# A change to a kernel

A Trainium2 kernel in raw Bass. Each change is traced through the code before it is run; then its result is given, and at the end why.

## The inputs

From the reference program:

~~~python
kernel_name = 'mk_flamingo_gated_d1_seqx_r4_fe80a8'
~~~

The reference program's inputs, by name, type and shape:

~~~text
x: float32 [32, 112, 256]
ctx_1024: float32 [32, 375, 256]
mask_BxS2_bk0: bool [32, 375]
g_xattn: float32 [1]
g_ffn: float32 [1]
L0_xattn_kv_gate: float32 []
L0_xattn_gamma_media: float32 [256]
L0_xattn_beta_media: float32 [256]
L0_xattn_gamma_lat: float32 [256]
L0_xattn_beta_lat: float32 [256]
L0_xattn_Wq: float32 [256, 512]
L0_xattn_Wk: float32 [256, 512]
L0_xattn_Wv: float32 [256, 512]
L0_xattn_Wout: float32 [512, 256]
L0_ffn_conf_w: float32 [8, 256]
L0_ffn_conf_b: float32 [8]
L0_ffn_gate_w: float32 [8, 1024, 256]
L0_ffn_up_w: float32 [8, 1024, 256]
L0_ffn_down_w: float32 [8, 256, 1024]
L0_ffn_wealth: float32 [8]
~~~

## The kernel

This version passes the check below. Parts that the changes do not touch are left out, as marked.

~~~python
from contextlib import ExitStack
import concourse.bass as bass
from concourse import mybir
F32 = mybir.dt.float32
F32R = mybir.dt.float32r
F16 = mybir.dt.float16
I32 = mybir.dt.int32
U8 = mybir.dt.uint8
ALU = mybir.AluOpType
ACT = mybir.ActivationFunctionType
AX = mybir.AxisListType
P = 128
B, S, D = 32, 112, 256
SC = 375
CJ, CP = 3, 125
KD = D // P
H, DH = 8, 64
INNER = H * DH
MB = INNER // P
NK = SC + S + 1
QC = NK
TC = NK + S
KC = 4
KR = NK // KC
E, I = 8, 1024
IB = I // P
SCALE = DH ** -0.5
EPS = 1e-5
NEG = -1e30
PQ, PZ, PK, PV_, NPIECE = 0, 2, 4, 4 + MB, 4 + MB + KC
PRO = 2 + NPIECE
QB = MB // 2
SLOT_PIECES = {0: [PQ, PQ + 1], 2: [PK, PK + 1], 3: [PK + 2], 4: [PK + 3, PV_], 5: [PV_ + 1], 6: [PV_ + 2], 7: [PV_ + 3]}
SLOTS = 3
LN_MAX = D ** 0.5
TOP = 2.0 ** 14
P_TOP = 2.0 ** 12
TOK = B * S
PAIRS = B // 2
PADT = -(-(2 * S + P - 1) // P)
CAP = TOK + PADT * P - 2 * S
NT = (2 * TOK + E * (P - 1)) // P
XROWS = E * CAP + P
XW = D + 2
WCOL = 3 * KD * I
WG, WU, WD = 0, KD * I, 2 * KD * I
WPB = B // E
WCH = WCOL // WPB
AHEAD = 4
assert AHEAD * P * E <= 2 * (TOK - 2 * S)
WLD, WAHEAD = 8, 2
ORDER = (0, 2, 3, 1, 4, 5, 6, 7)
RCHAIN = 26
CHOOSE_AT = {2: (2, 2, 1), 3: (2, 2, 1), 4: (2, 1, 1)}
def build(nc, x, ctxt, mask, scal, lnw, wqkv, wout, confw, confbw, wffn, out):
    xs = nc.dram_tensor("routed_rows", (XROWS, XW), F32).ap()
    wsp = nc.dram_tensor("split_experts", (E, P, 2, WCOL), F32).ap()
    ctx = ExitStack()
    with ctx:
        def sem(name):
            return ctx.enter_context(nc.semaphore(name))
        def sb(name, shape, dt, stack=ctx):
            return stack.enter_context(nc.sbuf_tensor(name, shape, dt))
        def psum(name, shape, stack):
            return stack.enter_context(nc.psum_tensor(name, shape, F32))
# ... lines 66 to 71 left out
        before = sb("before", [1, E, E], F32)
# ... lines 73 to 127 left out
        zT = sb("zT", [P, KD, TC], F32, pa)
        wr = sb("wr", [P, 4, KD * INNER], F32, pa)
        wparts = sb("wparts", [P, 2, WCH], F32R, pa)
        kT[1] = sb("kT1", [P, 2, MB, NK], F16, pa)
# ... lines 132 to 156 left out
        bn = sb("bn", [P, 4, 6], F32, pa)
# ... lines 158 to 161 left out
        z = sb("z", [P, 4, D], F32, pa)
        ms = [sb(f"ms{i}", [S, NK], F32, pa) for i in range(2)]
        nmax = [sb(f"nmax{i}", [S, H], F32, pa) for i in range(2)]
        pr = [sb(f"pr{i}", [S, NK], F32, pa) for i in range(2)]
        rsum = [sb(f"rsum{i}", [S, H], F32, pa) for i in range(2)]
        pT = [sb(f"pT{i}", [KR, 2, KC, P], F16, pa) for i in range(2)]
        rinv = sb("rinv", [S, H], F32, pa)
        ao = sb("ao", [S, INNER], F32, pa)
        aoT = sb("aoT", [P, 2, MB, S], F16, pa)
        bn1 = sb("bn1", [S, 6], F32, pa)
        mv1 = sb("mv1", [S, 2], F32, pa)
        rs1 = sb("rs1", [S, 2], F32, pa)
        z2 = [sb(f"z2_{i}", [S, D], F32, pa) for i in range(2)]
        z2T = sb("z2T", [P, KD, S], F32, pa)
        wstage = wr[:, :, :].rearrange("p a c -> p (a c)")[:, 0:WCH]
        wsq = ws[:, :, :, :].rearrange("p h i c -> p (h i c)").bitcast(F32).rearrange("p (i c) -> p i c", i=4)
        pp = ExitStack()
        simP = [psum(f"simP{i}", [P, 512], pp) for i in range(2)]
        ptP = [psum(f"ptP{i}", [P, KC, P], pp) for i in range(2)]
        oP = psum("oP", [P, INNER], pp)
        fP = [psum(f"fP{i}", [P, 512], pp) for i in range(2)]
        tP = psum("tP", [P, 512], pp)
        aoT_P = tP[:, 0:MB * S].rearrange("p (m s) -> p m s", m=MB)
        y_P = tP[0:S, 0:D]
        z2T_P = tP[:, D:D + KD * S].rearrange("p (k s) -> p k s", k=KD)
        lg_P = tP[0:S, 480:480 + E]
        rank_P = ptP[1][0:S, 0, S:P]
        tot_P = ptP[1][0:S, 1, S:S + E]
        pp.close()
        pa.close()
        pb = ExitStack()
        W2 = sb("W2", [P, SLOTS, 2, WCOL], F32R, pb)
        xT = [sb(f"xT{i}", [P, 2, KD, P], F32R, pb) for i in range(2)]
        sg = [sb(f"sg{i}", [P, 512], F32, pb) for i in range(2)]
        act_h = [sb(f"act_h{i}", [P, 512], F32, pb) for i in range(2)]
        aT = [[sb(f"aT{t}{i}", [P, 2, IB // 2, P], F32R, pb) for i in range(2)] for t in range(2)]
        ysb = [sb(f"ysb{i}", [P, D], F32, pb) for i in range(2)]
        ppb = ExitStack()
        gP = [psum(f"gP{i}", [P, 512], ppb) for i in range(2)]
        uP = [psum(f"uP{i}", [P, 512], ppb) for i in range(2)]
        aP = [psum(f"aP{i}", [P, IB // 2, P], ppb) for i in range(2)]
        xP = psum("xP", [P, KD, P], ppb)
        yP = psum("yP", [P, D], ppb)
        ppb.close()
        pb.close()
        s_carry = sem("s_carry")
        s_wld, s_cld, s_const, s_ident, s_pad0 = sem("s_wld"), sem("s_cld"), sem("s_const"), sem("s_ident"), sem("s_pad0")
        s_squares, s_lnkv, s_bound, s_small, s_sch, s_fit = sem("s_squares"), sem("s_lnkv"), sem("s_bound"), sem("s_small"), sem("s_sch"), sem("s_fit")
        s_wsplit, s_wready, s_gate, s_dconst = sem("s_wsplit"), sem("s_wready"), sem("s_gate"), sem("s_dconst")
        s_xc = [sem(f"s_xc{i}") for i in range(2)]
        s_mask = [sem(f"s_mask{i}") for i in range(2)]
        s_xres = [sem(f"s_xres{i}") for i in range(2)]
        s_x1st = [sem(f"s_x1st{i}") for i in range(2)]
        s_bn, s_mv, s_rch, s_rstd, s_z = sem("s_bn"), sem("s_mv"), sem("s_rch"), sem("s_rstd"), sem("s_z")
        s_piece, s_phi, s_plo = sem("s_piece"), sem("s_phi"), sem("s_plo")
        s_zhi, s_zsplit, s_madd = sem("s_zhi"), sem("s_zsplit"), sem("s_madd")
        s_sim, s_max, s_exp, s_pt = sem("s_sim"), sem("s_max"), sem("s_exp"), sem("s_pt")
        s_pthi, s_ptlo, s_pv = sem("s_pthi"), sem("s_ptlo"), sem("s_pv")
        s_rinv, s_ao, s_aot, s_aohi, s_aolo, s_y, s_x1 = [sem(n) for n in (
            "s_rinv", "s_ao", "s_aot", "s_aohi", "s_aolo", "s_y", "s_x1")]
        s_bn1, s_mv1, s_rch1, s_rs1, s_z2, s_z2t, s_z2c, s_logit, s_lg = [sem(n) for n in (
            "s_bn1", "s_mv1", "s_rch1", "s_rs1", "s_z2", "s_z2t", "s_z2c", "s_logit", "s_lg")]
        s_rexp, s_route, s_oh, s_gexp, s_rank, s_slots, s_zcopy, s_scat = [sem(n) for n in (
            "s_rexp", "s_route", "s_oh", "s_gexp", "s_rank", "s_slots", "s_zcopy", "s_scat")]
        s_wst, s_whi, s_wlo, s_wput = sem("s_wst"), sem("s_whi"), sem("s_wlo"), sem("s_wput")
        s_order, s_padr, s_tab, s_tabch, s_padw = [sem(n) for n in ("s_order", "s_padr", "s_tab", "s_tabch", "s_padw")]
        s_wld2 = [sem(f"s_wld2_{i}") for i in range(WAHEAD)]
        s_xt = [sem(f"s_xt{i}") for i in range(4)]
        s_xtp, s_xthi, s_xtlo, s_gu, s_silu, s_act = [sem(n) for n in (
            "s_xtp", "s_xthi", "s_xtlo", "s_gu", "s_silu", "s_act")]
        s_at, s_athi, s_atlo, s_down, s_yw, s_add = [sem(n) for n in (
            "s_at", "s_athi", "s_atlo", "s_down", "s_yw", "s_add")]
        def need(eng, semaphore, count):
            if not isinstance(count, int) or count > 0:
                eng.wait_ge(semaphore, count)
        def apart(eng):
            eng.sem_inc(s_carry, 1)
        def holds(b, lo, hi):
            return lo <= b <= hi if isinstance(b, int) else True
        def seq(b, n):
            if isinstance(b, int) and b > B - 3 and n >= PK:
                n -= KD
            return b * NPIECE + (PRO + n)
        def zseq(b, k):
            return k if isinstance(b, int) and b == 0 else seq(b - 2, PZ + k)
        block = ctx.enter_context(nc.Block())
        @block.sync
        def _(sp):
            def load_rows(b, p):
                need(sp, s_z, b - 1)
                apart(sp)
                bb = bass.ds(b, 1)
                sp.dma_start(xc[p][:, :, :], ctxt[bb, :, :].rearrange("a (p j) d -> (a p) j d", j=CJ)).then_inc(s_xc[p], 16)
                sp.dma_start(xl[p][:, :], x[bb, :, :].rearrange("a s d -> (a s) d")).then_inc(s_xc[p], 16)
            def load_mask(b, p):
                need(sp, s_madd, b - 1)
                apart(sp)
                sp.dma_start(mraw[p][:, :], mask[bass.ds(b, 1), :].to_broadcast([S, SC])).then_inc(s_mask[p], 16)
            def load_residual(b, p):
                need(sp, s_x1, b - 1)
                apart(sp)
                sp.dma_start(xres[p][:, :], x[bass.ds(b, 1), :, :].rearrange("a s d -> (a s) d")).then_inc(s_xres[p], 16)
            def store_x1(b, p):
                sp.wait_ge(s_x1, b + 1)
                apart(sp)
                sp.dma_start(out[bass.ds(b * S, S), :], x1[p][:, :]).then_inc(s_x1st[p], 16)
            def stage_weights(e, q):
                sp.wait_ge(s_wready, 2)
                need(sp, s_wlo, e * WPB + q)
                apart(sp)
                sp.dma_start(wstage, wffn[bass.ds(e, 1), :, q * WCH:(q + 1) * WCH].rearrange("a p c -> (a p) c")).then_inc(s_wst, 16)
            def put_weights(e, q):
                sp.wait_ge(s_wlo, e * WPB + q + 1)
                apart(sp)
                sp.dma_start(wsp[bass.ds(e, 1), :, :, q * WCH:(q + 1) * WCH].rearrange("a p h c -> (a p) h c"),
                             wparts[:, :, :].bitcast(F32)).then_inc(s_wput, 16)
# ... lines 278 to 334 left out
        def _(pool):
            nc.gpsimd.memset(ident[:, :], 0.0).then_inc(s_ident, 1)
            nc.gpsimd.memset(ones[:, :], 1.0).then_inc(s_ident, 1)
            nc.gpsimd.memset(minus_half[:, :], -0.5)
            for i in range(2):
# ... lines 340 to 346 left out
            nc.gpsimd.memset(counts[:, :], 0.0)
            nc.gpsimd.memset(padrows[:, :], 0.0).then_inc(s_ident, 1)
            nc.gpsimd.iota(iot[:, :], pattern=[[1, 64]], base=0, channel_multiplier=1)
            nc.gpsimd.iota(iot2[:, 0, :, :], pattern=[[1, E], [0, E]], base=0, channel_multiplier=0)
            nc.gpsimd.iota(iot2[:, 1, :, :], pattern=[[0, E], [1, E]], base=0, channel_multiplier=0).then_inc(s_ident, 1)
            pool.wait_ge(s_ident, 4)
            nc.gpsimd.affine_select(out=ident[:, :], in_=ident[:, :], compare_op=ALU.not_equal, fill=1.0,
                                    base=0, pattern=[[-1, P]], channel_multiplier=1)
            nc.gpsimd.affine_select(out=earlier[:, :], in_=ones[0:S, 0:S], compare_op=ALU.is_gt, fill=0.0,
                                    base=0, pattern=[[1, S]], channel_multiplier=-1).then_inc(s_const, 1)
            pool.wait_ge(s_dconst, 1)
            pool.dma_start(xs[E * CAP:E * CAP + P, :], padrows[:, :]).then_inc(s_pad0, 16)
            pool.dma_start(out[TOK:TOK + P, :], padrows[:, 0:D]).then_inc(s_pad0, 16)
            def rstd(b):
                chain = [0]
                def link(ins):
                    chain[0] += 1
                    ins.then_inc(s_rch, 1)
                    pool.wait_ge(s_rch, b * 7 + chain[0])
                    apart(pool)
                pool.wait_ge(s_mv, b + 1)
                need(pool, s_z, b)
                apart(pool)
                link(nc.gpsimd.tensor_scalar(rs_t[:, :], mv[:, :, 1], EPS, None, ALU.add))
                link(nc.gpsimd.tensor_tensor(rs[:, :], rs_t[:, :], minus_half[:, 0:4], ALU.pow))
                lat = rs[:, 3:4]
                link(nc.gpsimd.tensor_tensor(rs_t[:, 0:1], mv[:, 3, 1:2], lat, ALU.mult))
                link(nc.gpsimd.tensor_scalar(rs_t[:, 1:2], rs_t[:, 0:1], lat, EPS, ALU.mult, ALU.add))
                link(nc.gpsimd.tensor_tensor(rs_t[:, 2:3], rs_t[:, 1:2], minus_half[:, 0:1], ALU.pow))
                link(nc.gpsimd.tensor_tensor(lat, lat, rs_t[:, 2:3], ALU.mult))
                link(nc.gpsimd.tensor_tensor(shift[:, :], mv[:, :, 0], rs[:, :], ALU.mult))
                nc.gpsimd.tensor_scalar(shift[:, :], shift[:, :], -1.0, None, ALU.mult).then_inc(s_rstd, 1)
            def rows_lo(b, p):
                pool.wait_ge(s_zhi, b + 1)
                apart(pool)
                nc.gpsimd.tensor_tensor(zTs[p][:, 1, :, :], zT[:, :, :], zTs[p][:, 0, :, :], ALU.subtract).then_inc(s_zsplit, 1)
            def mask_bias(b, p):
                pool.wait_ge(s_mask[p], load_count(b, p, 16))
                need(pool, s_max, H * (b - 1))
                apart(pool)
                nc.gpsimd.tensor_scalar(madd[p][:, 0:SC].rearrange("q (j r) -> q j r", j=CJ),
                                        mraw[p][:, :].rearrange("q (r j) -> q j r", j=CJ),
                                        NEG, None, ALU.mult).then_inc(s_madd, 1)
# ... lines 390 to 402 left out
                apart(pool)
                nc.gpsimd.tensor_tensor(wparts[:, 1, :], wstage, wparts[:, 0, :].bitcast(F32), ALU.subtract).then_inc(s_wlo, 1)
            def scatter(pair):
                pool.wait_ge(s_slots, pair + 1)
                pool.wait_ge(s_zcopy, pair * 2 + 2)
                if isinstance(pair, int) and pair == PAIRS - 1:
                    pool.wait_ge(s_padw, 16 * E)
                    for t in range(AHEAD):
                        pool.wait_ge(s_xt[t], 16)
                apart(pool)
                for p in range(2):
                    for c in range(2):
                        pool.indirect_dma_start(xs[:, :], bass.IndirectOffsetOnAxis(ap=slot_i[:, c, p:p + 1], axis=0),
                                                zrow[:, p, c, :], None).then_inc(s_scat, 16)
            def load_count(b, p, step):
                return (b // 2 + 1) * step if isinstance(b, int) else (b - p) * (step // 2) + step
            def load_tile(t, k):
                early = isinstance(t, int) and t < AHEAD
                row = pool.value_load(first_i[0:1, t:t + 1] if early else t_row_i[0:1, t:t + 1] if isinstance(t, int) else t_row_i[0:1, bass.ds(t, 1)],
                                      min_val=0, max_val=E * CAP)
                pool.dma_start(xt[k][:, :], xs[bass.ds(row, P), :]).then_inc(s_xt[k], 16)
            def body(b, p, j=None):
                if isinstance(b, int) and B - 2 <= b < B:
                    split_weights(b)
                if holds(b, 0, B - 2):
                    mask_bias(b + 1, 1 - p)
                if holds(b, 0, B - 3):
                    rows_lo(b + 2, p)
                if holds(b, 0, B - 4):
                    rstd(b + 3)
                if holds(b, 1, B):
                    rstd1(b - 1)
                if isinstance(b, int) and b == B:
                    pool.wait_ge(s_order, 1)
                    pool.wait_ge(s_padw, 16 * E)
                    pool.wait_ge(s_scat, 64 * (PAIRS - 1))
                    for t in range(AHEAD):
                        load_tile(t, t)
                if p == 1 and holds(b, 3, B + 1):
                    scatter((b - 3) // 2 if isinstance(b, int) else j - 1)
                if holds(b, 0, B - 3):
                    need(pool, s_z2, b)
                    split_weights(b)
            rstd(0)
            pool.wait_ge(s_sch, 3)
            nc.gpsimd.tensor_tensor(small[:, :], bound[:, :], minus_half[:, 0:5], ALU.pow).then_inc(s_small, 1)
            mask_bias(0, 0)
            rows_lo(0, 0)
            rstd(1)
            rows_lo(1, 1)
            rstd(2)
            body(0, 0)
            body(1, 1)
            with pool.Fori(1, PAIRS - 2) as j:
                body(j * 2, 0, j)
                body(j * 2 + 1, 1, j)
            for b in range(B - 4, B + 2):
                body(b, b % 2)
            def add_tile(t, k):
                pool.wait_ge(s_yw, t + 1)
                apart(pool)
                pool.indirect_dma_start(out[:, :], bass.IndirectOffsetOnAxis(ap=xt[k][:, D:D + 1].bitcast(I32), axis=0),
                                        ysb[k % 2][:, :], None, compute_op=ALU.add).then_inc(s_add, 16)
            def step(t, k):
                if holds(t, 2, NT):
                    pool.wait_ge(s_add, t * 16 - 16)
                    apart(pool)
                if holds(t, AHEAD - 2, NT - 3):
                    load_tile(t + 2, (k + 2) % 4)
                if holds(t, 1, NT):
                    add_tile(t - 1, (k - 1) % 4)
            pool.wait_ge(s_tab, 1)
            pool.wait_ge(s_scat, 64 * PAIRS)
            pool.wait_ge(s_pad0, 32)
            pool.wait_ge(s_x1st[0], 16 * PAIRS)
            pool.wait_ge(s_x1st[1], 16 * PAIRS)
            for t in range(3):
                step(t, t % 4)
            with pool.Fori(0, 14) as j:
                for k in range(4):
                    step(j * 4 + (3 + k), (3 + k) % 4)
            for t in range(59, NT + 1):
                step(t, t % 4)
            pool.wait_ge(s_add, 16 * NT)
        @block.scalar
        def _(act):
            for i in range(3):
                act.dma_start(wr[:, i, :], wqkv[i, :, :]).then_inc(s_wld, 16)
            act.dma_start(wr[:, 3, :], wout[:, :]).then_inc(s_wld, 16)
            act.dma_start(scal_sb[:, :], scal[0:1, :].to_broadcast([P, 3])).then_inc(s_cld, 16)
            act.dma_start(lnv[:, :, :], lnw[:, :, :]).then_inc(s_cld, 16)
            act.dma_start(confT[:, :, :], confw[:, :, :]).then_inc(s_cld, 16)
            act.dma_start(confb[:, :, :].rearrange("p a e -> p (a e)"), confbw[0:1, :].to_broadcast([S, 2 * E])).then_inc(s_cld, 16)
            act.wait_ge(s_cld, 64)
            nc.scalar.activation(gates[:, :], scal_sb[:, 0:2], ACT.Tanh).then_inc(s_gate, 1)
            act.wait_ge(s_lnkv, 1)
            nc.scalar.activation(lnsq[:, 0:2, :], lnv[:, 0:4:2, :], ACT.Square, scale=LN_MAX, accum_out=sq[:, 4:5])
            nc.scalar.activation(lnsq[:, 2:4, :], lnv[:, 1:4:2, :], ACT.Square, accum_out=sq[:, 5:6])
            nc.scalar.activation(lnsq[:, 4, :], lnkv[:, 0, :], ACT.Square, scale=LN_MAX, accum_out=sq[:, 6:7])
            nc.scalar.activation(lnsq[:, 5, :], lnkv[:, 1, :], ACT.Square, accum_out=sq[:, 7:8])
            act.wait_ge(s_wld, 64)
            for i in range(4):
                last = nc.scalar.activation(wsq[:, i, :], wr[:, i, :], ACT.Square, accum_out=sq[:, i:i + 1])
            last.then_inc(s_squares, 1)
            def weights_hi(i):
                act.wait_ge(s_fit, 1)
                nc.scalar.activation(ws[:, 0, i, :], wr[:, i, :], ACT.Copy, scale=fit[:, i:i + 1]).then_inc(s_wsplit, 1)
            def norm_rows(b, p, part):
                if part == 0:
                    act.wait_ge(s_rstd, b + 1)
                    need(act, s_piece, 0 if isinstance(b, int) and b == 0 else zseq(b - 1, KD - 1) + 1)
                    for i in range(2):
                        nc.scalar.activation(z[0:CP, i, :], xc[p][:, i, :], ACT.Identity, bias=shift[0:CP, i:i + 1], scale=rs[0:CP, i:i + 1])
                else:
                    nc.scalar.activation(z[0:CP, 2, :], xc[p][:, 2, :], ACT.Identity, bias=shift[0:CP, 2:3], scale=rs[0:CP, 2:3])
                    nc.scalar.activation(z[0:S, 3, :], xl[p][:, :], ACT.Identity, bias=shift[0:S, 3:4], scale=rs[0:S, 3:4]).then_inc(s_z, 1)
            def rows_out(b):
                need(act, s_zsplit, b)
                if isinstance(b, int) and b == 0:
                    act.wait_ge(s_fit, 2)
                for k in range(KD):
                    act.wait_ge(s_piece, zseq(b, k) + 1)
                    nc.scalar.activation(zT[:, k, 0:SC], fP[k][:, 0:SC], ACT.Identity,
                                         bias=lnv[:, 1, k:k + 1], scale=lnv[:, 0, k:k + 1]).then_inc(s_phi, 1)
            def rows_hi(b, p):
                act.wait_ge(s_plo, zseq(b, KD - 1) + 1)
                nc.scalar.activation(zTs[p][:, 0, :, :], zT[:, :, :], ACT.Copy).then_inc(s_zhi, 1)
            def piece_hi(b, p, n):
                act.wait_ge(s_piece, seq(b - 1, n) + 1)
                src = fP[n % 2]
                if n < PZ:
                    o, i = qT[p][:, 0, n * QB:(n + 1) * QB, 0:S], src[:, 0:QB * S].rearrange("p (m s) -> p m s", m=QB)
                elif n < PV_:
                    o, i = kT[p][:, 0, n - PK, :], src[:, 0:NK]
                else:
                    o, i = v[p][:, 0, n - PV_, :], src[0:KR, 0:INNER]
                nc.scalar.activation(o, i, ACT.Copy, scale=1.0 / TOP).then_inc(s_phi, 1)
            def exps(b, p, h):
                n = b * H + h
                act.wait_ge(s_max, n + 1)
                need(act, s_pt, n - 1)
                nc.scalar.activation(pr[h % 2][:, :], ms[h % 2][:, :], ACT.Exp, bias=nmax[p][:, h:h + 1], scale=-1.0,
                                     accum_out=rsum[p][:, h:h + 1]).then_inc(s_exp, 1)
            def probs_hi(b, h):
                n = b * H + h
                act.wait_ge(s_pt, n + 1)
                need(act, s_pv, n - 1)
                nc.scalar.activation(pT[h % 2][:, 0, :, 0:S], ptP[h % 2][0:KR, :, 0:S], ACT.Copy, scale=P_TOP).then_inc(s_pthi, 1)
            def heads_out_hi(b):
                act.wait_ge(s_aot, b + 1)
                nc.scalar.activation(aoT[:, 0, :, :], aoT_P, ACT.Copy, scale=1.0 / P_TOP).then_inc(s_aohi, 1)
            def norm2_out(b):
                act.wait_ge(s_z2t, b + 1)
                nc.scalar.activation(z2T[:, :, :], z2T_P, ACT.Copy).then_inc(s_z2c, 1)
            def copy_rows(b, p, pair):
                act.wait_ge(s_z2, b + 1)
                need(act, s_scat, pair * 64)
                nc.scalar.activation(zrow[:, p, 0, 0:D], z2[p][:, :], ACT.Copy)
                nc.scalar.activation(zrow[:, p, 1, 0:D], z2[p][:, :], ACT.Copy).then_inc(s_zcopy, 1)
            def route_exps(pair):
                act.wait_ge(s_lg, pair * 2 + 2)
                nc.scalar.activation(ex[:, :, :], lg[:, :, :], ACT.Exp, scale=-1.0).then_inc(s_rexp, 1)
            def route_gap(pair):
                act.wait_ge(s_oh, pair + 1)
                nc.scalar.activation(gexp[:, :], gap[:, :], ACT.Exp).then_inc(s_gexp, 1)
            def body(b, p, last_pair=None):
                for h in range(H):
                    if h == 4 and holds(b, 1, B):
                        heads_out_hi(b - 1)
                    if holds(b, 0, B - 3):
                        if h == 1:
                            rows_out(b + 2)
                        if h == 2:
                            rows_hi(b + 2, p)
                    if holds(b, 0, B - 2):
                        for n in SLOT_PIECES.get(h, []):
                            piece_hi(b + 1, 1 - p, n)
                    if h < 2 and holds(b, 1, B):
                        probs_hi(b - 1, H - 2 + h)
                    if h >= 2 and holds(b, 0, B - 1):
                        probs_hi(b, h - 2)
                    if holds(b, 0, B - 1):
                        exps(b, p, h)
                    if h == 7 and holds(b, 1, B):
                        norm2_out(b - 1)
                    if h in (5, 6) and holds(b, 0, B - 4):
                        norm_rows(b + 3, 1 - p, h - 5)
                    if h == 5 and holds(b, 2, B + 1):
                        copy_rows(b - 2, p, (b - 2) // 2 if isinstance(b, int) else last_pair)
                    if p == 1 and holds(b, 3, B + 1):
                        pair_ = (b - 3) // 2 if isinstance(b, int) else last_pair
                        if h == 1:
                            route_exps(pair_)
                        if h == 5:
                            route_gap(pair_)
            for part in range(2):
                norm_rows(0, 0, part)
            for i in range(2):
                weights_hi(i)
            rows_out(0)
            rows_hi(0, 0)
            for i in range(2, 4):
                weights_hi(i)
            for part in range(2):
                norm_rows(1, 1, part)
            for n in range(NPIECE):
                if n == PZ:
                    rows_out(1)
                    rows_hi(1, 1)
                elif n != PZ + 1:
                    piece_hi(0, 0, n)
            for part in range(2):
                norm_rows(2, 0, part)
            body(0, 0)
            body(1, 1)
            with act.Fori(1, PAIRS - 2) as j:
                body(j * 2, 0, j - 1)
                body(j * 2 + 1, 1, j - 1)
            for b in range(B - 4, B + 2):
                body(b, b % 2)
            def tile_hi(t, q):
                act.wait_ge(s_xtp, t + 1)
                nc.scalar.activation(xT[q][:, 0, :, :], xP[:, :, :], ACT.Copy).then_inc(s_xthi, 1)
            def silu(t, i):
                act.wait_ge(s_gu, t * 2 + (i + 1))
                need(act, s_act, (t - 1) * 2 + (i + 1))
                nc.scalar.activation(sg[i][:, :], gP[i][:, :], ACT.Silu).then_inc(s_silu, 1)
            def act_hi(t, q, i):
                act.wait_ge(s_at, t * 2 + (i + 1))
                need(act, s_down, t)
                nc.scalar.activation(aT[q][i][:, 0, :, :], aP[i][:, :, :], ACT.Copy).then_inc(s_athi, 1)
            def weigh(t, k):
                act.wait_ge(s_down, t + 2)
                need(act, s_add, (t - 1) * 16)
                nc.scalar.activation(ysb[k % 2][:, :], yP[:, :], ACT.Copy, scale=xt[k][:, D + 1:D + 2]).then_inc(s_yw, 1)
            def step(t, k):
                q = k % 2
                if holds(t, 0, NT - 1):
                    silu(t, 0)
                if holds(t, 1, NT):
                    act_hi(t - 1, 1 - q, 1)
                if holds(t, 0, NT - 2):
                    tile_hi(t + 1, 1 - q)
                if holds(t, 0, NT - 1):
                    silu(t, 1)
                if holds(t, 0, NT - 1):
                    act_hi(t, q, 0)
# ... lines 650 to 660 left out
        def _(dve):
            dve.wait_ge(s_ident, 4)
            nc.vector.tensor_copy(turn[:, :], iot[0:1, :])
            nc.vector.tensor_tensor(before[:, :, :], iot2[:, 1, :, :], iot2[:, 0, :, :], ALU.is_le)
# ... lines 665 to 673 left out
            def load_count(b, p, step):
                return (b // 2 + 1) * step if isinstance(b, int) else (b - p) * (step // 2) + step
            def norm_stats(b, p):
                dve.wait_ge(s_xc[p], load_count(b, p, 32))
                for i in range(CJ):
                    nc.vector.bn_stats(bn[0:CP, i, :], xc[p][:, i, :])
                nc.vector.bn_stats(bn[0:S, 3, :], xl[p][:, :]).then_inc(s_bn, 1)
                dve.wait_ge(s_bn, b + 1)
                need(dve, s_rstd, b)
                apart(dve)
                for i in range(CJ):
                    nc.vector.bn_aggr(mv[0:CP, i, :], bn[0:CP, i, :])
                nc.vector.bn_aggr(mv[0:S, 3, :], bn[0:S, 3, :]).then_inc(s_mv, 1)
            def latents_out(b):
                need(dve, s_zsplit, b)
                for k in range(KD):
                    dve.wait_ge(s_phi, zseq(b, k) + 1)
                    src = fP[k][:, SC:SC + S]
                    nc.vector.tensor_scalar(zT[:, k, SC:SC + S], src, lnkv[:, 0, k:k + 1], lnkv[:, 1, k:k + 1], ALU.mult, ALU.add)
                    nc.vector.tensor_scalar(zT[:, k, QC:QC + S], src, lnv[:, 2, k:k + 1], lnv[:, 3, k:k + 1], ALU.mult, ALU.add).then_inc(s_plo, 1)
            def piece_lo(b, p, n):
                dve.wait_ge(s_phi, seq(b - 1, n) + 1)
                src = fP[n % 2]
                if n < PZ:
                    half = slice(n * QB, (n + 1) * QB)
                    o, hi, i = qT[p][:, 1, half, 0:S], qT[p][:, 0, half, 0:S], src[:, 0:QB * S].rearrange("p (m s) -> p m s", m=QB)
                elif n < PV_:
                    o, hi, i = kT[p][:, 1, n - PK, :], kT[p][:, 0, n - PK, :], src[:, 0:NK]
                else:
                    o, hi, i = v[p][:, 1, n - PV_, :], v[p][:, 0, n - PV_, :], src[0:KR, 0:INNER]
                nc.vector.scalar_tensor_tensor(out=o, in0=i, scalar=1.0 / TOP, in1=hi, op0=ALU.mult, op1=ALU.subtract).then_inc(s_plo, 1)
# ... lines 705 to 713 left out
            def probs_lo(b, h):
                n = b * H + h
                dve.wait_ge(s_pthi, n + 1)
                nc.vector.scalar_tensor_tensor(out=pT[h % 2][:, 1, :, 0:S], in0=ptP[h % 2][0:KR, :, 0:S], scalar=P_TOP,
                                               in1=pT[h % 2][:, 0, :, 0:S], op0=ALU.mult, op1=ALU.subtract).then_inc(s_ptlo, 1)
            def sums_inverse(b, p):
                dve.wait_ge(s_exp, b * H + H)
                nc.vector.reciprocal(rinv[:, :], rsum[p][:, :]).then_inc(s_rinv, 1)
# ... lines 722 to 727 left out
            def heads_out_lo(b):
                dve.wait_ge(s_aohi, b + 1)
                nc.vector.scalar_tensor_tensor(out=aoT[:, 1, :, :], in0=aoT_P, scalar=1.0 / P_TOP, in1=aoT[:, 0, :, :],
                                               op0=ALU.mult, op1=ALU.subtract).then_inc(s_aolo, 1)
# ... lines 732 to 743 left out
            def norm2(b, p):
                dve.wait_ge(s_rs1, b + 1)
                need(dve, s_zcopy, b - 1)
                nc.vector.tensor_scalar(z2[p][:, :], x1[p][:, :], mv1[:, 0:1], rs1[:, 1:2], ALU.subtract, ALU.mult).then_inc(s_z2, 1)
            def per_expert(ap):
                return ap.unsqueeze(1).to_broadcast([S, 2, E])
            def per_batch(ap):
                return ap.unsqueeze(2).to_broadcast([S, 2, E])
            chain = [0]
            def after_last(pair):
                need(dve, s_route, pair * RCHAIN + chain[0])
            def link(ins):
                chain[0] += 1
                ins.then_inc(s_route, 1)
# ... lines 758 to 786 left out
            def route_rank(pair):
                dve.wait_ge(s_rank, pair + 1)
                link(nc.vector.tensor_tensor(tmp[:, :, :], rank_P.rearrange("p (a e) -> p a e", a=2), per_expert(counts[:, :]), ALU.add))
                after_last(pair)
                link(nc.vector.tensor_tensor(counts[:, :], counts[:, :], tot_P, ALU.add))
# ... lines 792 to 815 left out
            def over(ap):
                return ap.unsqueeze(1).to_broadcast([1, E, E])
# ... lines 818 to 831 left out
            def pad_rows():
                tlink(nc.vector.tensor_tensor(pad_row_f[:, :], counts[0:1, :], reg_off[:, :], ALU.add))
                nc.vector.tensor_copy(pad_row_i[:, :], pad_row_f[:, :]).then_inc(s_padr, 1)
            tchain = [0]
            def tlink(ins):
                tchain[0] += 1
                ins.then_inc(s_tabch, 1)
                dve.wait_ge(s_tabch, tchain[0])
            def body(b, p, j=None):
                for h in range(H):
                    routing = p == 1 and holds(b, 3, B + 1)
                    if routing:
                        pair_ = (b - 3) // 2 if isinstance(b, int) else j - 1
                    def choose_some(point):
                        if routing and h in CHOOSE_AT:
                            done = sum(sum(CHOOSE_AT[i]) for i in CHOOSE_AT if i < h) + sum(CHOOSE_AT[h][:point])
                            for n in range(done, done + CHOOSE_AT[h][point]):
                                choose(pair_, n)
                    if h == 3 and holds(b, 1, B):
                        heads_out(b - 1, 1 - p)
                    if holds(b, 0, B - 1):
                        masked_max(b, p, h)
                    if h == 2 and holds(b, 1, B):
                        sums_inverse(b - 1, 1 - p)
                    choose_some(0)
                    if h == 1 and holds(b, 2, B + 1):
                        logits(b - 2, p, (b - 2) // 2 if isinstance(b, int) else j - 1)
                    if h == 1 and holds(b, 0, B - 3):
                        latents_out(b + 2)
                    if holds(b, 0, B - 2):
                        for n in SLOT_PIECES.get(h, []):
                            piece_lo(b + 1, 1 - p, n)
                    if h == 4 and holds(b, 1, B):
                        heads_out_lo(b - 1)
                    if h == 6 and holds(b, 1, B):
                        norm2(b - 1, 1 - p)
                    choose_some(1)
                    if h == 5 and routing:
                        if holds(b, 0, B - 1):
                            dve.wait_ge(s_pthi, b * H + (h - 1))
                        route_rank(pair_)
                    if h < 2 and holds(b, 1, B):
                        probs_lo(b - 1, H - 2 + h)
                    if h >= 2 and holds(b, 0, B - 1):
                        probs_lo(b, h - 2)
                    choose_some(2)
                    if h == 5 and isinstance(b, int) and b == B - 1:
                        order_experts()
                        pad_rows()
                    if h == 5 and holds(b, 1, B):
                        residual(b - 1, 1 - p)
                    if holds(b, 0, B - 4):
                        if h == 3:
                            norm_stats(b + 3, 1 - p)
                    if routing:
                        if h == 6:
                            route_weights(pair_)
                        if h == 7:
                            route_place(pair_)
            def logits(b, p, pair):
                dve.wait_ge(s_logit, b + 1)
                need(dve, s_rexp, pair)
                nc.vector.tensor_tensor(lg[:, p, :], lg_P, confb[:, 0, :], ALU.add).then_inc(s_lg, 1)
            norm_stats(0, 0)
            dve.wait_ge(s_cld, 64)
            nc.vector.tensor_scalar(lnkv[:, :, :], lnv[:, 2:4, :], scal_sb[:, 2:3], None, ALU.mult).then_inc(s_lnkv, 1)
            def slink(n, ins):
                ins.then_inc(s_sch, 1)
                dve.wait_ge(s_sch, n)
            def weights_lo(i):
                dve.wait_ge(s_wsplit, i + 1)
                return nc.vector.scalar_tensor_tensor(out=ws[:, 1, i, :], in0=wr[:, i, :], scalar=fit[:, i:i + 1], in1=ws[:, 0, i, :],
                                                      op0=ALU.mult, op1=ALU.subtract)
            dve.wait_ge(s_bound, 1)
            slink(1, nc.vector.tensor_reduce(bound[:, 4:5], simP[0][:, 4:8], AX.X, ALU.add))
            slink(2, nc.vector.tensor_scalar(bound[:, 4:5], bound[:, 4:5], 2.0, 1e-30, ALU.mult, ALU.max))
            slink(3, nc.vector.tensor_scalar(bound[:, 0:4], simP[0][:, 0:4], 1e-30, None, ALU.max))
            dve.wait_ge(s_small, 1)
            slink(4, nc.vector.tensor_scalar(small[:, :].bitcast(I32), small[:, :].bitcast(I32), 0x7F800000, None, ALU.bitwise_and))
            nc.vector.tensor_scalar(fit[:, :], small[:, :], TOP, None, ALU.mult).then_inc(s_fit, 1)
            dve.wait_ge(s_fit, 1)
            nc.vector.tensor_scalar(lnkv[:, :, :], lnkv[:, :, :], fit[:, 4:5], None, ALU.mult)
            nc.vector.tensor_scalar(lnv[:, :, :], lnv[:, :, :], fit[:, 4:5], None, ALU.mult).then_inc(s_fit, 1)
            slink(5, nc.vector.tensor_scalar(held[:, :], fit[:, 0:3], small[:, 4:5], None, ALU.mult))
            nc.vector.tensor_tensor(twice[:, 0:1], held[:, 0:1], held[:, 1:2], ALU.mult)
            slink(6, nc.vector.tensor_tensor(twice[:, 1:2], held[:, 2:3], fit[:, 3:4], ALU.mult))
            slink(7, nc.vector.reciprocal(undo[:, :], twice[:, :]))
            nc.vector.tensor_scalar(sim_undo[:, :], undo[:, 0:1], -SCALE, None, ALU.mult)
            dve.wait_ge(s_gate, 1)
            nc.vector.tensor_scalar(gates[:, 0:1], gates[:, 0:1], undo[:, 1:2], None, ALU.mult).then_inc(s_fit, 1)
            weights_lo(0)
            weights_lo(1).then_inc(s_wready, 1)
            dve.wait_ge(s_fit, 3)
            latents_out(0)
            weights_lo(2)
            weights_lo(3).then_inc(s_wready, 1)
            norm_stats(1, 1)
            dve.wait_ge(s_const, 1)
            for n in range(NPIECE):
                if n == PZ:
                    latents_out(1)
                elif n != PZ + 1:
                    piece_lo(0, 0, n)
            norm_stats(2, 0)
            body(0, 0)
            body(1, 1)
            with dve.Fori(1, PAIRS - 2) as j:
                body(j * 2, 0, j)
                body(j * 2 + 1, 1, j)
            for b in range(B - 4, B + 2):
                body(b, b % 2)
            def tile_lo(t, q):
                dve.wait_ge(s_xthi, t + 1)
                nc.vector.tensor_tensor(xT[q][:, 1, :, :], xP[:, :, :], xT[q][:, 0, :, :].bitcast(F32), ALU.subtract).then_inc(s_xtlo, 1)
            def gated(t, i):
                dve.wait_ge(s_silu, t * 2 + (i + 1))
                need(dve, s_at, (t - 1) * 2 + (i + 1))
                nc.vector.tensor_tensor(act_h[i][:, :], uP[i][:, :], sg[i][:, :], ALU.mult).then_inc(s_act, 1)
            def act_lo(t, q, i):
                dve.wait_ge(s_athi, t * 2 + (i + 1))
                nc.vector.tensor_tensor(aT[q][i][:, 1, :, :], aP[i][:, :, :], aT[q][i][:, 0, :, :].bitcast(F32), ALU.subtract).then_inc(s_atlo, 1)
            def step(t, k):
                q = k % 2
                if holds(t, 0, NT - 1):
                    gated(t, 0)
                if holds(t, 1, NT):
                    act_lo(t - 1, 1 - q, 1)
                if holds(t, 0, NT - 2):
                    tile_lo(t + 1, 1 - q)
                if holds(t, 0, NT - 1):
                    gated(t, 1)
                if holds(t, 0, NT - 1):
                    act_lo(t, q, 0)
            def tile_table():
                tlink(nc.vector.tensor_tensor(placed[:, :, :], at_place[:, :, :], over(counts[0:1, :]), ALU.mult))
                tlink(nc.vector.tensor_reduce(cnt_p[:, :], placed[:, :, :], AX.X, ALU.add))
                tlink(nc.vector.tensor_scalar(nt_i[:, :], cnt_p[:, :], float(P - 1), None, ALU.add))
                tlink(nc.vector.tensor_scalar(nt_i[:, :], nt_i[:, :], P.bit_length() - 1, None, ALU.arith_shift_right))
                tlink(nc.vector.tensor_copy(nt_f[:, :], nt_i[:, :]))
                tlink(nc.vector.tensor_tensor(nt_cum[:, :, :], before[:, :, :], over(nt_f[:, :]), ALU.mult))
                tlink(nc.vector.tensor_reduce(tile_end[:, :], nt_cum[:, :, :], AX.X, ALU.add))
                tlink(nc.vector.tensor_copy(tile_end_i[:, :], tile_end[:, :]))
                tlink(nc.vector.tensor_tensor(past[:, :, :], turn[:, :].unsqueeze(2).to_broadcast([1, 64, E]),
                                              tile_end[:, :].unsqueeze(1).to_broadcast([1, 64, E]), ALU.is_ge))
                tlink(nc.vector.tensor_reduce(t_exp[:, :], past[:, :, :], AX.X, ALU.add))
                tlink(nc.vector.tensor_scalar(t_exp_i[:, :], t_exp[:, :], float(E - 1), None, ALU.min))
                tlink(nc.vector.tensor_tensor(jump[:, :], region[:, 1:E + 1], region[:, 0:E], ALU.subtract))
                tlink(nc.vector.scalar_tensor_tensor(out=jump[:, :], in0=nt_f[:, :], scalar=-float(P), in1=jump[:, :], op0=ALU.mult, op1=ALU.add))
                tlink(nc.vector.tensor_tensor(past_jump[:, :, :], past[:, :, :], jump[:, :].unsqueeze(1).to_broadcast([1, 64, E]), ALU.mult))
                tlink(nc.vector.tensor_reduce(t_row[:, :], past_jump[:, :, :], AX.X, ALU.add))
# ... lines 982 to 995 left out
        def _(pe):
            PARTS = [(0, 0), (0, 1), (1, 0)]
            def product(o, lhs, rhs, blocks):
                todo = [(k, a, c) for k in range(blocks) for a, c in PARTS]
                for n, (k, a, c) in enumerate(todo):
                    last = nc.tensor.matmul(o, lhs(k, a), rhs(k, c), start=n == 0, stop=n == len(todo) - 1)
                return last
            def weight(i):
                return ws[:, :, i, :].rearrange("p h (k c) -> p h k c", k=KD)
            def bank_free(number):
                need(pe, s_phi, number - 1)
                need(pe, s_plo, number - 1)
            def rows_T(b):
                pe.wait_ge(s_z, b + 1)
                for k in range(KD):
                    bank_free(zseq(b, k))
                    for i in range(CJ):
                        nc.tensor.transpose(fP[k][:, i * CP:(i + 1) * CP], z[0:CP, i, k * P:(k + 1) * P], ident[0:CP, 0:CP])
                    nc.tensor.transpose(fP[k][:, SC:SC + S], z[0:S, 3, k * P:(k + 1) * P], ident[0:S, 0:S]).then_inc(s_piece, 1)
# ... lines 1015 to 1065 left out
            def out_proj(b):
                pe.wait_ge(s_aolo, b + 1)
                wo = ws[:, :, 3, :].rearrange("p h (m d) -> p h m d", m=MB)
                product(y_P, lambda k, a: aoT[:, a, k, :], lambda k, a: wo[:, a, k, :], MB).then_inc(s_y, 1)
            def norm2_T(b, p):
                pe.wait_ge(s_z2, b + 1)
                for k in range(KD):
                    last = nc.tensor.transpose(z2T_P[:, k, :], z2[p][:, k * P:(k + 1) * P], ident[0:S, 0:S])
                last.then_inc(s_z2t, 1)
            def confidences(b):
                pe.wait_ge(s_z2c, b + 1)
                need(pe, s_lg, b)
                for k in range(KD):
                    last = nc.tensor.matmul(lg_P, z2T[:, k, :], confT[:, k, :], start=k == 0, stop=k == KD - 1)
                last.then_inc(s_logit, 1)
            def ranks(b, pair):
                pe.wait_ge(s_oh, pair + 1)
                pe.wait_ge(s_ptlo, b * H + 2 if holds(b, 0, B - 1) else B * H)
                nc.tensor.matmul(rank_P[:, 0:E], earlier[:, :], both[:, 0, :], start=True, stop=True)
                nc.tensor.matmul(rank_P[:, E:2 * E], earlier[:, :], both[:, 1, :], start=True, stop=False)
                nc.tensor.matmul(rank_P[:, E:2 * E], ones[0:S, 0:S], both[:, 0, :], start=False, stop=True)
                nc.tensor.matmul(tot_P, ones[0:S, 0:S], both[:, 0, :], start=True, stop=False)
                nc.tensor.matmul(tot_P, ones[0:S, 0:S], both[:, 1, :], start=False, stop=True).then_inc(s_rank, 1)
            def body(b, p, pair=None):
                for h in range(H):
                    if h % 2 == 0 and holds(b, 0, B - 1):
                        sims(b, p, h)
                    if h == 4 and holds(b, 1, B):
                        heads_T(b - 1)
                    if h == 1 and holds(b, 0, B - 3):
                        rows_T(b + 2)
                    if holds(b, 0, B - 2):
                        for n in SLOT_PIECES.get(h, []):
                            piece(b + 1, 1 - p, n)
                    if h == 5 and holds(b, 1, B):
                        out_proj(b - 1)
                    if h == 7 and holds(b, 1, B):
                        norm2_T(b - 1, 1 - p)
                    if h < 2 and holds(b, 1, B):
                        probs_T(b - 1, H - 2 + h)
                    if h == 5 and p == 1 and holds(b, 3, B + 1):
                        ranks(b, (b - 3) // 2 if isinstance(b, int) else pair)
                    if h >= 2 and holds(b, 0, B - 1):
                        probs_T(b, h - 2)
                    if h < 3 and holds(b, 1, B):
                        values(b - 1, 1 - p, H - 3 + h)
                    if h >= 3 and holds(b, 0, B - 1):
                        values(b, p, h - 3)
                    if h == 0 and holds(b, 2, B + 1):
                        confidences(b - 2)
            pe.wait_ge(s_const, 1)
            rows_T(0)
            pe.wait_ge(s_squares, 1)
            nc.tensor.matmul(simP[0][:, 0:8], ones[:, :], sq[:, :], start=True, stop=True).then_inc(s_bound, 1)
            pe.wait_ge(s_wready, 1)
            for n in range(NPIECE):
                if n == PZ:
                    rows_T(1)
                elif n != PZ + 1:
                    if n == PV_:
                        pe.wait_ge(s_wready, 2)
                    piece(0, 0, n)
            body(0, 0)
            body(1, 1)
            with pe.Fori(1, PAIRS - 2) as j:
                body(j * 2, 0)
                body(j * 2 + 1, 1, j - 1)
            for b in range(B - 4, B + 2):
                body(b, b % 2)
            def tile_T(t, k):
                pe.wait_ge(s_xt[k], t // 4 * 16 + 16 if isinstance(t, int) else (t - k) * 4 + 16)
                need(pe, s_xtlo, t)
                for i in range(KD):
                    last = nc.tensor.transpose(xP[:, i, :], xt[k][:, i * P:(i + 1) * P], ident[:, :])
                last.then_inc(s_xtp, 1)
            def weights_of(slot_, a, off, n):
                return W2[:, bass.ds(slot_, 1), a, off:off + n].rearrange("p s c -> p (s c)")
            def gate_up(t, q, i, slot_):
                if i == 0:
                    pe.wait_ge(s_xtlo, t + 1)
                need(pe, s_act, (t - 1) * 2 + (i + 1))
                for o, w in ((gP[i], WG), (uP[i], WU)):
                    last = product(o[:, :], lambda k, a: xT[q][:, a, k, :],
                                   lambda k, a: weights_of(slot_, a, w + k * I + i * 512, 512), KD)
                last.then_inc(s_gu, 1)
            def act_T(t, i):
                pe.wait_ge(s_act, t * 2 + (i + 1))
                need(pe, s_atlo, (t - 1) * 2 + (i + 1))
                for m in range(IB // 2):
                    last = nc.tensor.transpose(aP[i][:, m, :], act_h[i][:, m * P:(m + 1) * P], ident[:, :])
                last.then_inc(s_at, 1)
            def down(t, q, slot_):
                pe.wait_ge(s_atlo, t * 2 + 2)
                need(pe, s_yw, t)
                product(yP[:, :], lambda k, a: aT[q][k // 4][:, a, k % 4, :],
                        lambda k, a: weights_of(slot_, a, WD + k * D, D), IB).then_inc(s_down, 1)
            def expert_of(t):
                ap = t_exp_i[0:1, t:t + 1] if isinstance(t, int) else t_exp_i[0:1, bass.ds(t, 1)]
                return pe.value_load(ap, min_val=0, max_val=E - 1)
            def weights_there(e, parts):
                for c in range(WAHEAD):
                    pe.wait_ge(s_wld2[c], e * (16 * WLD // WAHEAD) + 16 * parts // WAHEAD)
# ... lines 1168 to 1200 left out
def kernel(**inputs):
# ... lines 1202 to 1206 left out
    def blocks(w):
        r, c = w.shape[-2:]
        w = w.reshape(w.shape[:-2] + (r // P, P, c))
        return np.moveaxis(w, -3, -2).reshape(w.shape[:-3] + (P, r // P * c))
    vec = lambda name: a[name].reshape(KD, P).T
    data = {
# ... lines 1213 to 1216 left out
        "lnw": np.stack([vec("L0_xattn_" + n) for n in ("gamma_media", "beta_media", "gamma_lat", "beta_lat")], axis=1),
        "wqkv": np.stack([blocks(a["L0_xattn_W" + n]) for n in "qkv"]),
        "wout": blocks(a["L0_xattn_Wout"]),
        "confw": blocks(a["L0_ffn_conf_w"].T).reshape(P, KD, E),
        "confbw": np.concatenate([a["L0_ffn_conf_b"], a["L0_ffn_wealth"]]).reshape(1, 2 * E),
# ... lines 1222 to 1224 left out
    aps = {k: nc.dram_tensor(k, w.shape, mybir.dt.from_np(w.dtype), kind="ExternalInput").ap() for k, w in data.items()}
    out = nc.dram_tensor("out", (TOK + P, D), F32, kind="ExternalOutput").ap()
# ... lines 1227 to 1230 left out
~~~

## The check

Each version is built for the chip and then run in the instruction-level simulator with its race detector on. The run must end, and the outputs must be finite and agree with the reference within bounds. A version can fail by a data race, a semaphore race, a deadlock, NaN or inf, wrong values, a read of memory that it has not written, or a refusal by the build. The simulator fills memory that was never written with NaN and refuses most reads of bytes that still belong to an earlier tile.

## Change 1, to the kernel above

~~~diff
--- before.py
+++ after.py
@@ -205,7 +205,8 @@
         ppb.close()
         pb.close()
         s_carry = sem("s_carry")
-        s_wld, s_cld, s_const, s_ident, s_pad0 = sem("s_wld"), sem("s_cld"), sem("s_const"), sem("s_ident"), sem("s_pad0")
+        s_wld = [sem(f"s_wld{i}") for i in range(4)]
+        s_cld, s_const, s_ident, s_pad0 = sem("s_cld"), sem("s_const"), sem("s_ident"), sem("s_pad0")
         s_squares, s_lnkv, s_bound, s_small, s_sch, s_fit = sem("s_squares"), sem("s_lnkv"), sem("s_bound"), sem("s_small"), sem("s_sch"), sem("s_fit")
         s_wsplit, s_wready, s_gate, s_dconst = sem("s_wsplit"), sem("s_wready"), sem("s_gate"), sem("s_dconst")
         s_xc = [sem(f"s_xc{i}") for i in range(2)]
@@ -446,11 +447,11 @@
             rstd(0)
             pool.wait_ge(s_sch, 3)
             nc.gpsimd.tensor_tensor(small[:, :], bound[:, :], minus_half[:, 0:5], ALU.pow).then_inc(s_small, 1)
+            rstd(1)
             mask_bias(0, 0)
             rows_lo(0, 0)
-            rstd(1)
+            rstd(2)
             rows_lo(1, 1)
-            rstd(2)
             body(0, 0)
             body(1, 1)
             with pool.Fori(1, PAIRS - 2) as j:
@@ -486,13 +487,13 @@
             pool.wait_ge(s_add, 16 * NT)
         @block.scalar
         def _(act):
-            for i in range(3):
-                act.dma_start(wr[:, i, :], wqkv[i, :, :]).then_inc(s_wld, 16)
-            act.dma_start(wr[:, 3, :], wout[:, :]).then_inc(s_wld, 16)
             act.dma_start(scal_sb[:, :], scal[0:1, :].to_broadcast([P, 3])).then_inc(s_cld, 16)
             act.dma_start(lnv[:, :, :], lnw[:, :, :]).then_inc(s_cld, 16)
             act.dma_start(confT[:, :, :], confw[:, :, :]).then_inc(s_cld, 16)
             act.dma_start(confb[:, :, :].rearrange("p a e -> p (a e)"), confbw[0:1, :].to_broadcast([S, 2 * E])).then_inc(s_cld, 16)
+            for i in range(3):
+                act.dma_start(wr[:, i, :], wqkv[i, :, :]).then_inc(s_wld[i], 16)
+            act.dma_start(wr[:, 3, :], wout[:, :]).then_inc(s_wld[3], 16)
             act.wait_ge(s_cld, 64)
             nc.scalar.activation(gates[:, :], scal_sb[:, 0:2], ACT.Tanh).then_inc(s_gate, 1)
             act.wait_ge(s_lnkv, 1)
@@ -500,8 +501,8 @@
             nc.scalar.activation(lnsq[:, 2:4, :], lnv[:, 1:4:2, :], ACT.Square, accum_out=sq[:, 5:6])
             nc.scalar.activation(lnsq[:, 4, :], lnkv[:, 0, :], ACT.Square, scale=LN_MAX, accum_out=sq[:, 6:7])
             nc.scalar.activation(lnsq[:, 5, :], lnkv[:, 1, :], ACT.Square, accum_out=sq[:, 7:8])
-            act.wait_ge(s_wld, 64)
             for i in range(4):
+                act.wait_ge(s_wld[i], 16)
                 last = nc.scalar.activation(wsq[:, i, :], wr[:, i, :], ACT.Square, accum_out=sq[:, i:i + 1])
             last.then_inc(s_squares, 1)
             def weights_hi(i):
@@ -597,9 +598,9 @@
                             route_gap(pair_)
             for part in range(2):
                 norm_rows(0, 0, part)
-            for i in range(2):
-                weights_hi(i)
+            weights_hi(0)
             rows_out(0)
+            weights_hi(1)
             rows_hi(0, 0)
             for i in range(2, 4):
                 weights_hi(i)
@@ -892,9 +893,10 @@
                 dve.wait_ge(s_logit, b + 1)
                 need(dve, s_rexp, pair)
                 nc.vector.tensor_tensor(lg[:, p, :], lg_P, confb[:, 0, :], ALU.add).then_inc(s_lg, 1)
-            norm_stats(0, 0)
             dve.wait_ge(s_cld, 64)
             nc.vector.tensor_scalar(lnkv[:, :, :], lnv[:, 2:4, :], scal_sb[:, 2:3], None, ALU.mult).then_inc(s_lnkv, 1)
+            norm_stats(0, 0)
+            norm_stats(1, 1)
             def slink(n, ins):
                 ins.then_inc(s_sch, 1)
                 dve.wait_ge(s_sch, n)
@@ -920,19 +922,18 @@
             dve.wait_ge(s_gate, 1)
             nc.vector.tensor_scalar(gates[:, 0:1], gates[:, 0:1], undo[:, 1:2], None, ALU.mult).then_inc(s_fit, 1)
             weights_lo(0)
-            weights_lo(1).then_inc(s_wready, 1)
             dve.wait_ge(s_fit, 3)
             latents_out(0)
+            weights_lo(1).then_inc(s_wready, 1)
             weights_lo(2)
             weights_lo(3).then_inc(s_wready, 1)
-            norm_stats(1, 1)
+            norm_stats(2, 0)
             dve.wait_ge(s_const, 1)
             for n in range(NPIECE):
                 if n == PZ:
                     latents_out(1)
                 elif n != PZ + 1:
                     piece_lo(0, 0, n)
-            norm_stats(2, 0)
             body(0, 0)
             body(1, 1)
             with dve.Fori(1, PAIRS - 2) as j:
@@ -1114,9 +1115,9 @@
                     if h == 0 and holds(b, 2, B + 1):
                         confidences(b - 2)
             pe.wait_ge(s_const, 1)
-            rows_T(0)
             pe.wait_ge(s_squares, 1)
             nc.tensor.matmul(simP[0][:, 0:8], ones[:, :], sq[:, :], start=True, stop=True).then_inc(s_bound, 1)
+            rows_T(0)
             pe.wait_ge(s_wready, 1)
             for n in range(NPIECE):
                 if n == PZ:
~~~

### Trace

1. The hunks, in order.
- `s_wld` becomes four semaphores, one per slice `wr[:, i, :]`.
- Pool prologue: `rstd(1)` moves ahead of `mask_bias(0, 0)` and `rows_lo(0, 0)`, and `rstd(2)` ahead of `rows_lo(1, 1)` (`rs`, `shift`, `mv`; `s_mv`, `s_z`, `s_rstd`, `s_zhi`).
- ACT: the four `s_cld` DMAs go first, and the weight DMAs increment `s_wld[i]`.
- ACT: `wait_ge(s_wld[i], 16)` precedes each square.
- ACT: `weights_hi(1)` moves after `rows_out(0)` (`ws`, `s_wsplit`, `fP`).
- DVE: the `lnkv` product comes first, then `norm_stats(0, 0)` and `norm_stats(1, 1)` (`bn`, `mv`, `xc`; `s_bn`, `s_rstd`).
- DVE: `weights_lo(1)` moves after `latents_out(0)`, and `norm_stats(2, 0)` moves ahead of the piece loop.
- PE: `rows_T(0)` moves after the bound matmul (`simP[0]`, `fP`, `s_bound`).

2. Weight loads. Each `s_wld[i]` takes one DMA of 16, and the square of `wr[:, i, :]` waits for 16. The Trainium skill, "DMA: Bandwidth & Descriptors", states that the full 16 means all data has landed. `weights_hi(i)` follows all four waits on ACT, and `weights_lo(i)` waits `s_wsplit >= i+1`. `s_cld` still totals 64. Three more semaphores stay below the 256 on the core, of which some are reserved. Any use of `s_wld` in left-out lines cannot be checked.

3. Can the early `norm_stats(1, 1)` block DVE? It waits `s_xc[1] >= 32` (`load_count(1, 1, 32)`). In `load_rows(1, 1)` the `need(sp, s_z, 0)` is skipped, but its place in the SP order is left out. It then waits `s_bn >= 2` and `s_rstd >= 1`. `rstd(0)` is the first Pool prologue call and needs only `s_mv >= 1` from `norm_stats(0, 0)`. DVE gets through.

4. Does `bn_stats` of batch 1 overwrite `bn` under `bn_aggr` of batch 0? Batch 0 ends with four `bn_aggr` reading `bn`, the last one incrementing `s_mv`. Batch 1 opens with `dve.wait_ge(s_xc[1], 32)`, a DMA semaphore, then writes `bn[0:CP, 0, :]`. No DVE line waits on `s_mv`. In the old order `slink` waited on later DVE instructions between the two calls, and now the calls are adjacent. This is a write after a read on one engine. The Trainium skill, "PSUM — Partial Sum Buffer", states that the VectorE queue is strict FIFO. The VectorE page warns that a same-engine read after a write can be stale without a semaphore, and of a write after a read it does not say. Each overwritten slot is four instructions behind its reader: slot 0 is read, then come the aggregates of slots 1 to 3, then the write; slot 3 is read, then come the stats of slots 0 to 2, then the write. Issue is in order and the reader is earlier, so stale data is unlikely. No semaphore closes the pair, and it stays open as a possible race report.

5. `mv`. Batch 1's `bn_aggr` follows `need(dve, s_rstd, 1)`. The last read of `mv` in `rstd(0)` is a linked instruction, waited on through `s_rch` before the `s_rstd` increment. Batch 2 needs `s_rstd >= 2`, so `rstd(1)` has finished reading. Both overwrites are ordered.

6. `rstd(1)` on Pool waits `s_mv >= 2` and `s_z >= 1`. `s_z` reaches 1 at `norm_rows(0, 0, 1)` on ACT, after `s_squares` and `s_rstd >= 1`, with no dependence on `s_fit`. Before it Pool does `wait_ge(s_sch, 3)` and increments `s_small`. `s_sch` reaches 3 after `s_bound`, which PE now gives straight after `s_const` and `s_squares`. The overwrite of `rs` and `shift` follows `s_z >= 1`, the completion of ACT's last read for batch 0. The later `mask_bias(0, 0)` feeds `s_madd`, consumed in `body(0, 0)`.

7. PE. `rows_T(0)` waits `s_z >= 1`. With `NPIECE = 12` and `PRO = 14`, `zseq(0, k)` is 0 and 1, so `bank_free` needs counts of -1 and 0 and skips. `s_piece` goes to 2. The bound matmul increments `s_bound` only, so piece numbering is unchanged. It writes `simP[0]`, a bank apart from `fP`.

8. The split halves. ACT runs `weights_hi(0)` (`s_fit >= 1`, `s_wsplit` 1), then `rows_out(0)` (`s_fit >= 2`, `s_piece >= 1, 2`; `s_phi` 2), `weights_hi(1)` (`s_wsplit` 2), then `rows_hi(0, 0)` (`s_plo >= 2`). DVE runs `weights_lo(0)` (`s_wsplit >= 1`), then `latents_out(0)` (`s_phi >= 1, 2`; `s_plo` 2), then `weights_lo(1)` (`s_wsplit >= 2`). Every wait has an earlier producer. `s_wsplit` still counts in index order, and `s_wready` 1 still follows halves 0 and 1. `fP[k]` is read by DVE only after ACT's `s_phi`, so the bank is not shared.

9. Is there a cycle through `rstd(2)` and `norm_stats(2, 0)`? `norm_stats(2, 0)` waits `s_xc[0] >= 64`, and `load_rows(2, 0)` needs `s_z >= 1`, which also protects `xc[0]`. It then needs `s_rstd >= 2`, met in step 6, and gives `s_mv` 3. `rstd(2)` needs `s_mv >= 3` and `s_z >= 2`. ACT's `norm_rows(1, 1, 0)` needs `s_rstd >= 2` and `s_piece >= 2`, both met, so `s_z` is 2 before ACT's piece loop. Pool has passed `rows_lo(0, 0)` (`s_zhi >= 1`, `s_zsplit` 1), finishes `rstd(2)`, then waits `s_zhi >= 2` in `rows_lo(1, 1)`.

10. The piece loop for batch 0. `seq(-1, n) = n + 2`, and `zseq(1, k)` is 4 and 5. Pieces 0 and 1 bring `s_piece`, `s_phi` and `s_plo` to 4. `rows_T(1)` needs `s_z >= 2` and gives `s_piece` 6. `rows_out(1)` needs `s_zsplit >= 1`, `latents_out(1)` gives `s_plo` 6, and `rows_hi(1, 1)` gives `s_zhi` 2. None of these needs `rows_lo(1, 1)` or `s_rstd` 3. `norm_rows(2, 0)` needs `s_rstd >= 3` and `s_piece >= 6`. Among the printed lines the chain completes.

11. The one remaining cycle runs through SP. DVE now needs `load_rows(2, 0)` before its piece loop, and `load_rows(1, 1)` before `s_fit`. The SP sequence is left out, so that is not judged. `store_x1` and `put_weights` wait on later work, and `stage_weights` waits `s_wready >= 2`, which DVE gives before `norm_stats(2, 0)`.

12. `bn` for the later batches. `norm_stats(2, 0)` is separated from batch 1's aggregates by the `slink` waits. `norm_stats(3, 1)` at `h == 3` of `body(0, 0)` comes after the whole piece loop. The middle and last trips of the loops are untouched, with the same totals: three `rstd` and three `norm_stats` before `body(0, 0)`.

13. Weighing. No deadlock, count error or wrong operand follows from the printed lines. Two risks remain: the adjacent write of `bn` after `bn_aggr` in step 4, held only by VectorE queue order, and the unseen SP order. The riskiest cross-engine access is `rstd(1)` rewriting `rs` and `shift` early, closed by `need(pool, s_z, b)`, with `mv` closed by `need(dve, s_rstd, b)`. The forecast is a pass, with a data race on `bn` as the likeliest alternative.

Verdict before the run: it passes the check (chance of passing: 57 in 100).

### Result

The version failed with a data race.

~~~text
RaceCondition: Single-core race (core 0)
WRITE(bn) without proper synchronization with prior op READ(bn) which is DVE instruction #37, but this WRITE is only synchronized with DVE instructions through #36.
Prior Instruction I-3075 : DVE BNStatsAggregate out=[dt.float32@mv_set:[[8, 125], [1, 2]]] in=[dt.float32@bn_set:[[24, 125], [1, 6]]] 
Current Instruction I-3080 : DVE BNStats wait:S[s_xc1]>=32 out=[dt.float32@bn_set:[[24, 125], [1, 6]]] in=[dt.float32@xc1_set:[[768, 125], [1, 256]]] 
~~~

## Trying a fix

Step 4 found this: I-3075 is a batch 0 `bn_aggr` reading `bn` as DVE #37, and I-3080 is batch 1's `bn_stats`. Its `s_xc1>=32` wait covers no DVE completion, leaving #36 the latest covered. The missing wait is on `s_mv`.

~~~diff
--- before.py
+++ after.py
@@ -897,4 +897,5 @@
             nc.vector.tensor_scalar(lnkv[:, :, :], lnv[:, 2:4, :], scal_sb[:, 2:3], None, ALU.mult).then_inc(s_lnkv, 1)
             norm_stats(0, 0)
+            dve.wait_ge(s_mv, 1)
             norm_stats(1, 1)
             def slink(n, ins):
~~~

The last `bn_aggr` of batch 0 brings `s_mv` to 1, so all four reads finish before batch 1 rewrites `bn`. That aggregate needs neither `s_rstd` nor any later DVE work, so the wait adds no cycle, and every count stays as it was. `norm_stats(2, 0)` and `norm_stats(3, 1)` follow other completion waits on DVE. The left-out SP order and a fault hidden behind this one remain the risks, and both look small. Chance of passing: 86 in 100.

The patched version passed the check.

The pass confirms that the missing completion wait was the fault and that no second one hid behind it in this check; the patched version was not run on a chip. It is a cure: every reordering stays, and only the overlap of batch 1's first `bn_stats` with batch 0's aggregates is given up. Writing `need(dve, s_mv, b)` at the head of `norm_stats` would guard every adjacent pair; that form was not run.

## Why change 1 failed

The message supplies the deciding rule: for the race detector, queue order on VectorE does not order a write after a read; a wait on a completion count or an explicit drain has to. In the passing kernel, `slink`'s `dve.wait_ge(s_sch, n)` and the `s_fit` waits stood between the two calls. Harm on a chip is unsettled: the Trainium skill, "VectorE: DVE Perf Modes", measures stale same-engine reads after writes, which is a different pair.

The trace in hindsight. Step 4 found the exact pair and stated "No semaphore closes the pair", then left it as "a possible race report" because "Issue is in order and the reader is earlier, so stale data is unlikely." Step 13 followed with "The forecast is a pass". The unchecked assumption was that FIFO issue counts as ordering for the race detector. The wait is missing on every schedule, so it should have ranked first. The code showed the convention: Pool's `link` in `rstd`, `slink`, `tlink` and `dve.wait_ge(s_bn, b + 1)` all wait on the engine's own completions, and step 4 itself noted that the `slink` waits had separated the calls before.

The counts of steps 7 to 10 recount correctly. The SP order flagged in step 11 did not stop the patched version.

To carry over. When a reordering in raw Bass makes two calls that use the same bytes of a scratch tile adjacent on VectorE, ScalarE or GpSimd, check that a wait on a completion count that covers the earlier call's last use of them, or an explicit drain, precedes the later call's first write to them. The count may come from the earlier call or from a later compute instruction of the same engine, as the `slink` waits did before; so list the waits that used to stand between the calls.
